# A change to a kernel

A Trainium2 kernel in raw Bass. Each change is traced through the code before it is run; then its result is given, and at the end why.

## The inputs

The reference program's inputs, by name, type and shape:

~~~text
x: float32 [4, 512, 128]
ctx_1024: float32 [4, 32, 128]
mask_BxS2_bk0: bool [4, 32]
mask_BxSxS2_if1: int32 [4, 512, 32]
g_xattn: float32 [4]
g_ffn: float32 [4]
L0_xattn_Wq: float32 [128, 128]
L0_xattn_bq: float32 [128]
L0_xattn_Wk: float32 [128, 128]
L0_xattn_bk: float32 [128]
L0_xattn_Wv: float32 [128, 128]
L0_xattn_bv: float32 [128]
L0_xattn_Wo: float32 [128, 128]
L0_xattn_bo: float32 [128]
L0_ffn_weight: float32 [128, 128]
L0_ffn_bias: float32 [128]
L0_ffn_delta_w: float32 [128, 4]
L0_ffn_delta_act: float32 [1]
L1_xattn_Wq: float32 [128, 128]
L1_xattn_bq: float32 [128]
L1_xattn_Wk: float32 [128, 128]
L1_xattn_bk: float32 [128]
L1_xattn_Wv: float32 [128, 128]
L1_xattn_bv: float32 [128]
L1_xattn_Wo: float32 [128, 128]
L1_xattn_bo: float32 [128]
L1_ffn_Wr: float32 [128, 8]
L1_ffn_br: float32 [8]
L1_ffn_W1: float32 [8, 128, 512]
L1_ffn_b1: float32 [8, 512]
L1_ffn_g1: float32 [8, 512]
L1_ffn_be1: float32 [8, 512]
L1_ffn_W2: float32 [8, 512, 128]
L1_ffn_b2: float32 [8, 128]
L1_ffn_g2: float32 [8, 128]
L1_ffn_be2: float32 [8, 128]
L2_xattn_ln1_g: float32 [128]
L2_xattn_ln1_b: float32 [128]
L2_xattn_ln2_g: float32 [128]
L2_xattn_ln2_b: float32 [128]
L2_xattn_Wq: float32 [128, 1024]
L2_xattn_Wkv: float32 [128, 2048]
L2_xattn_Wo: float32 [1024, 128]
L2_ffn_w_ln1: float32 [128]
L2_ffn_Wq: float32 [128, 1024]
L2_ffn_Wkva: float32 [128, 48]
L2_ffn_Wkvb: float32 [16, 512]
L2_ffn_Wo: float32 [1024, 128]
L2_ffn_w_ln2: float32 [128]
L2_ffn_Wgate: float32 [128, 8]
L2_ffn_expert_bias: float32 [8]
L2_ffn_Wg: float32 [8, 128, 64]
L2_ffn_Wu: float32 [8, 128, 64]
L2_ffn_Wd: float32 [8, 64, 128]
L2_ffn_sWg: float32 [1, 128, 64]
L2_ffn_sWu: float32 [1, 128, 64]
L2_ffn_sWd: float32 [1, 64, 128]
L3_xattn_rms_scale: float32 [128]
L3_xattn_q_w: float32 [4, 128, 32]
L3_xattn_kv_w: float32 [2, 1, 128, 32]
L3_xattn_out_w: float32 [4, 32, 128]
L3_ffn_gate_w: float32 [64, 128]
L3_ffn_gate_bias: float32 [64]
L3_ffn_eg_w: float32 [64, 64, 128]
L3_ffn_eu_w: float32 [64, 64, 128]
L3_ffn_ed_w: float32 [64, 128, 64]
L3_ffn_sg_w: float32 [128, 128]
L3_ffn_su_w: float32 [128, 128]
L3_ffn_sd_w: float32 [128, 128]
~~~

## The kernel

This version passes the check below. Parts that the changes do not touch are left out, as marked.

~~~python
import concourse.bass as bass
from concourse import mybir
from collections import namedtuple
from contextlib import ExitStack
from itertools import chain
import numpy as np
FP32 = mybir.dt.float32
BF16 = mybir.dt.bfloat16
I32 = mybir.dt.int32
ALU = mybir.AluOpType
ACT = mybir.ActivationFunctionType
AX = mybir.AxisListType
P = 128
B, S, D = 4, 512, 128
T = S // P
K = 32
NK2 = S + K
# ... lines 18 to 21 left out
H2, HD2 = 16, 64
PAIRS = H2 * HD2 // P
LAT, ROPE, NOPE = 16, 32, 32
# ... lines 25 to 38 left out
def flamingo_kernel(nc, a, at, early_at, out):
    with ExitStack() as ctx:
        sem_sets = ([], [])
        def sems(parity, names, behind=None):
            first = behind.end if behind else 0
# ... lines 44 to 50 left out
        def sb(name, shape, dt=FP32):
            return ctx.enter_context(nc.sbuf_tensor(name, shape, dt))
        psum = ctx.enter_context(nc.psum_tensor("psum", [P, 8 * 512], FP32))
        def bank(i, n=1):
            return psum[:, 512 * i:512 * (i + n)]
        def chained(eng, sem, start=0):
            count = [start]
            def link(instruction):
                count[0] += 1
                instruction.then_inc(sem, 1)
                eng.wait_ge(sem, count[0])
            return link
# ... lines 63 to 72 left out
        def resident(name, *shape):
            offset, rows = at[name]
# ... lines 75 to 78 left out
        def early(name, *shape):
            offset, rows = early_at[name]
            return part(region_b, offset, [rows, *shape])
        ident, causal, fold32 = resident("ident", P), resident("causal", P), resident("fold32", 32)
# ... lines 83 to 96 left out
        wq2, wkv2, wo2 = resident("wq2", H2 * HD2), resident("wkv2", 2 * H2 * HD2), resident("wo2", PAIRS, D)
# ... lines 98 to 161 left out
        xn = sb("xn", [P, T, D])
        xnt = sb("xnt", [P, S])
        big = part(region_c, 0, [P, T, 512])
        pt = sb("pt", [P, 2, 512])
        red = sb("red", [P, T * H1])
        red2 = sb("red2", [P, T * H1])
        qtt = part(region_b, 0, [P, PAIRS, S])
        turned_f = part(region_a, 0, [P, 4, T, S])
        krot = part(region_a, 4 * T * S, [P, S])
        ktt = part(region_a, 5 * H2 * HD2, [P, PAIRS, NK2])
        kvt = sb("kvt", [P, NK2 + K])
        vtok = part(region_a, 0, [P, 5, H2 * HD2])
        aot = part(region_c, 0, [P, PAIRS, S])
        rows2 = sb("rows2", [P, 3 * 2 * NK2])
        prob2 = part(rows2, 0, [P, 3, 2 * NK2])
        turned = sb("turned", [P, 2 * 2 * T * 256])
        turned2 = part(turned, 0, [P, 4, T, 256])
# ... lines 179 to 196 left out
        ctx2 = pt
        kctx = sb("kctx", [P, 2 * PAIRS, K])
        nmax = sb("nmax", [P, T * H2])
        psum_of = sb("psum_of", [P, T * H2])
        rinv = sb("rinv", [P, T * H2])
# ... lines 202 to 209 left out
        gsum = sb("gsum", [P, T])
# ... lines 211 to 226 left out
        set_m = record(stats=stats, mv=mv, rstd=rstd, rtmp=rtmp, rstd2=rstd2, xn=xn, xnt=xnt, m8=m8, lg=lg, lge=lge, comb=comb,
                       gsum=gsum)
        set_f = record(stats=sb("stats_f", [P, T, 6]), mv=sb("mv_f", [P, T, 2]), rstd=sb("rstd_f", [P, T]),
                       rtmp=sb("rtmp_f", [P, T]), rstd2=sb("rstd2_f", [P, T]), xn=xn_f, xnt=xnt_f, m8=sb("m8_f", [P, T, 8]),
                       lg=sb("lg_f", [P, T, 8]), lge=sb("lge_f", [P, T, 8]), comb=sb("comb_f", [P, T, 8]),
                       gsum=sb("gsum_f", [P, T]))
# ... lines 233 to 235 left out
        def over(ap, axis, shape):
            return ap.unsqueeze(axis).broadcast_to(shape)
# ... lines 238 to 273 left out
        def load_weights(sp, names, sem):
            lo, hi = at[names[0]][0], at[names[1]][0]
# ... lines 276 to 440 left out
        NORM = ("stat", "mv", "rstd", "xn", "xt", "xnt")
        LOADS = ("load0", "load1", "load2", "load3")
        def norm_stats(dve, s, src, w, n=0):
# ... lines 444 to 519 left out
        def front(s, b, bk):
# ... lines 521 to 672 left out
            def vector(dve):
# ... lines 674 to 699 left out
                mx, rs = red[:, 0:T], red2[:, 0:T]
# ... lines 701 to 740 left out
                nc.vector.tensor_tensor(acc_f, bk.rearrange("p (t d) -> p t d", t=T),
                                        over(fb0[:, :], 1, [P, T, D]), ALU.add).then_inc(s.taken, 1)
# ... lines 743 to 750 left out
                for n in range(T + 2):
                    if n < T:
                        yield 23 + n
                        dve.wait_ge(s.made, made[f"sc1_{n}"])
                        nc.vector.tensor_tensor(heads(n), bk.rearrange("p (g k) -> p g k", k=K),
                                                over(cap1[:, n, :], 1, [P, H1, K]), ALU.min).then_inc(s.taken, 1)
                        dve.wait_ge(s.taken, made[f"sc1_{n}"])
                        nc.vector.tensor_reduce(red[:, H1 * n:H1 * (n + 1)], heads(n), AX.X, ALU.max).then_inc(s.maxed, 1)
                    if n >= 2:
# ... lines 760 to 763 left out
                        nc.vector.reciprocal(red2[:, H1 * t:H1 * (t + 1)], red[:, H1 * t:H1 * (t + 1)]).then_inc(s.rsum, 1)
                for half in range(2):
                    yield 29 + 3 * half
                    rows = slice(2 * half, 2 * half + 2)
                    dve.wait_ge(s.made, made[f"v1_{half}"])
                    nc.vector.tensor_tensor(acc_f[:, rows, :], bk[:, 0:2 * D].rearrange("p (t d) -> p t d", t=2),
                                            over(bo1[:, :], 1, [P, 2, D]), ALU.add).then_inc(s.taken, 1)
# ... lines 771 to 773 left out
            def gpsimd(pool):
# ... lines 775 to 785 left out
                for dst, src in ((kblk1, kt1), (vblk1, vt1)):
                    nc.gpsimd.tensor_tensor(dst[:, :, :], over(src[:, :], 1, [P, H1, K]),
                                            over(hmask1[:, :], 2, [P, H1, K]), ALU.mult).then_inc(s.blk, 1)
                yield 7
                pool.wait_ge(s.kvx, 1)
                for dst, src in ((kblk3, kt3[:, 0, :]), (vblk3, vt3[:, :])):
                    nc.gpsimd.tensor_tensor(dst[:, :, :], over(src, 1, [P, H3, K]),
                                            over(hmask3[:, :], 2, [P, H3, K]), ALU.mult).then_inc(s.blk, 1)
# ... lines 794 to 799 left out
                for n in range(T + 2):
                    yield 23 + n
                    if n < T:
                        pool.wait_ge(s.maxed, n + 1)
                        nc.gpsimd.tensor_tensor(heads(n), heads(n), over(red[:, H1 * n:H1 * (n + 1)], 2, [P, H1, K]),
                                                ALU.subtract).then_inc(s.shifted, 1)
# ... lines 806 to 820 left out
        def moe_1(s, b, w):
# ... lines 822 to 827 left out
            def y_rows(e, t):
                lo = (D + 1) * (t % 2)
                return y_bank(e, t // 2)[:, lo:lo + D + 1]
            def sums(e):
                rows = psum[:, 512 * (3 + 2 * (e % 2)):512 * (5 + 2 * (e % 2))].rearrange("p (h c) -> p h c", h=2)
                return (rows[:, :, 0:2 * (D + 1)].rearrange("p h (t c) -> p h t c", c=D + 1)[:, :, :, D],
                        rows[:, :, 2 * (D + 1):2 * (D + 1) + 2])
            def four(ap):
# ... lines 836 to 873 left out
            def scalar(act):
                act.wait_ge(s.xt, 1)
                nc.scalar.activation(w.xnt[:, :], bank(1), ACT.Copy).then_inc(s.xnt, 1)
                act.wait_ge(s.gshift, 1)
                nc.scalar.activation(w.lge[:, :, 0:8], w.lge[:, :, 0:8], ACT.Exp).then_inc(s.gexp, 1)
                def relu_hidden(e, f):
# ... lines 880 to 882 left out
                    nc.scalar.activation(chunk(hid, e, f), up_bank(FC * e + f), ACT.Relu,
                                         bias=b1_t[:, f, e:e + 1]).then_inc(s.relu, 1)
# ... lines 885 to 890 left out
                for i in range(E8 + 2):
# ... lines 892 to 898 left out
                    if i == 0:
                        act.wait_ge(s.gt, 1)
                        nc.scalar.activation(gate_t, bank(6)[0:E8, :], ACT.Copy).then_inc(s.gts, 1)
# ... lines 902 to 988 left out
            def tensor(pe):
                transpose_tokens(pe, s, w.xn, bank(1))
                pe.wait_ge(s.xnt, 1)
                for t in range(T):
                    mm = nc.tensor.matmul(bank(5)[:, 8 * t:8 * t + 8], w.xnt[:, P * t:P * (t + 1)], wr1[:, :],
                                          start=True, stop=True)
                mm.then_inc(s.logits, 1)
                def gate_rows():
                    pe.wait_ge(s.comb, 1)
                    for t in range(T):
                        mm = nc.tensor.transpose(bank(6)[0:E8, P * t:P * (t + 1)], w.comb[:, t, 0:8], ident[:, :])
# ... lines 1000 to 1005 left out
                def up(e, f):
# ... lines 1007 to 1011 left out
                    nc.tensor.matmul(up_bank(k), w1[:, e, P * f:P * (f + 1)], w.xnt[:, :],
                                     start=True, stop=True).then_inc(s.h, 1)
                def down(e, half):
# ... lines 1015 to 1017 left out
                    if half == 0 and e == 1:
                        pe.wait_ge(s.be, 2)
                    for t in (2 * half, 2 * half + 1):
                        for f in range(FC):
                            nc.tensor.matmul(y_rows(e, t), hid[:, e % 2, S * f + P * t:S * f + P * (t + 1)],
                                             w2[:, FC * e + f, :], start=(f == 0), stop=(f == FC - 1))
                def squares(e):
                    pe.wait_ge(s.total, e + 1)
                    for t in range(T):
                        at_col = 2 * (D + 1) + t % 2
                        mm = nc.tensor.matmul(y_bank(e, t // 2)[:, at_col:at_col + 1],
                                              hsq[:, e % 2, P * t:P * (t + 1)], ones_col, start=True, stop=True)
                    mm.then_inc(s.y, 1)
                for i in range(E8 + 1):
                    if i < E8:
                        up(i, 0)
                        up(i, 1)
                    yield 4 * i
                    if i >= 1:
                        down(i - 1, 0)
                    if i == 0:
                        gate_rows()
                    yield 4 * i + 1
                    if i < E8:
                        up(i, 2)
                        up(i, 3)
                    yield 4 * i + 2
                    if i >= 1:
                        down(i - 1, 1)
# ... lines 1047 to 1079 stand in the diff
                def _(sp):
                    clear_set(sp, 1 - k % 2)
                @block.gpsimd
# ... lines 1083 to 1097 stand in the diff
                    pe.wait_ge(s.xnt, 1)
                    for n, (kind, c) in enumerate(jobs):
                        w = wq2 if kind == "q" else wkv2
                        if n >= 4:
                            pe.wait_ge(s.ev_act if kind == "q" else s.ev_dve, n // 2 - 1)
                        nc.tensor.matmul(bank(n % 4), w[:, P * c:P * (c + 1)], kvt[:, 0:S], start=True,
                                         stop=True).then_inc(s.pq, 1)
                    for c in range(PAIRS):
# ... lines 1106 to 1123 stand in the diff
                            pe.wait_ge(s.ex, 2 * (u - 1))
# ... lines 1125 to 1183 stand in the diff
                            mm = nc.tensor.matmul(bank(0)[:, P * t:P * (t + 1)], aot[:, g, P * t:P * (t + 1)],
                                                  wo2[:, g, :], start=(g == 0), stop=(g == PAIRS - 1))
                    mm.then_inc(s.y, 1)
                @block.scalar
                def _(act):
                    for lo in (S, NK2):
                        nc.scalar.activation(kvt[:, lo:lo + K], kvcs[:, b % 2, :], ACT.Copy)
                    act.wait_ge(s.xt, 1)
                    nc.scalar.activation(kvt[:, 0:S], bank(7), ACT.Identity, bias=lb2[:, 0:1],
                                         scale=lg2[:, 0:1]).then_inc(s.xnt, 1)
                    for c in range(PAIRS):
# ... lines 1195 to 1238 stand in the diff
                    norm_apply(dve, s, 2, w, w.rstd2, w.xn, s.xn, x)
                    for c in range(PAIRS):
                        dve.wait_ge(s.pq, 2 * c + 2)
                        nc.vector.tensor_copy(ktt[:, c, 0:S], bank((2 * c + 1) % 4)).then_inc(s.ev_dve, 1)
                    dve.wait_ge(s.pq, 2 * PAIRS + 1)
                    for j in range(2):
                        lo = 64 * j
# ... lines 1246 to 1279 stand in the diff
        ATTENTION_2F = (*NORM, "pq", "cosm", "sinm", "rot", "lat", "latv", "s", "mx", "ex", "ri", "pn", "ta", "tb", "ca", "cb",
                        "o", "on", "y", "y1")
        def attention_2f(k, b):
            s = sems(k % 2, ATTENTION_2F)
            x, w = xs[b % 3], set_m
            units = PAIRS * T
            LAG = 3
            groups = PAIRS // 2
            def keys(u):
                return P * (u % T + 1)
            def s_bank(u, j):
                return bank(2 * (u % 2) + j)
            def both_scores(u):
                return bank(2 * (u % 2), 2).rearrange("p (j k) -> p j k", j=2)[:, :, 0:keys(u)]
            def rows_of(u):
                return part(rows2, 2 * S * (u % 4), [P, 2, S]) if u % 4 < 3 else part(turned, 0, [P, 2, S])
            def turned_to(u, j):
                p, t = u // T, u % T
                return turned_f[:, 2 * (p % 2) + j, 0:t + 1, P * t:P * (t + 1)]
            def o_bank(p):
                return bank(6 + p // 2 % 2)
            with nc.Block() as block:
                @block.sync
                def _(sp):
                    clear_set(sp, 1 - k % 2)
                @block.gpsimd
                def _(pool):
                    norm_rstd(pool, s, w, LN_EPS)
# ... lines 1308 to 1311 left out
                    for n in range(PAIRS + 1):
                        pool.wait_ge(s.sinm, n + 1)
                        pool.wait_ge(s.cosm, n + 1)
                        dst = krot[:, :] if n == 0 else qtt[:, n - 1, :]
                        nc.gpsimd.tensor_tensor(dst, dst, pt[:, n % 2, :], ALU.add).then_inc(s.rot, 1)
                    for u in range(units):
                        pool.wait_ge(s.ri, u + 1)
                        rows = rows_of(u)[:, :, 0:keys(u)]
                        nc.gpsimd.tensor_tensor(rows, rows, over(rinv[:, 2 * u:2 * u + 2], 2, [P, 2, keys(u)]),
                                                ALU.mult).then_inc(s.pn, 1)
                @block.tensor
                def _(pe):
                    transpose_tokens(pe, s, xn, bank(7))
                    pe.wait_ge(s.xnt, 1)
                    for n in range(PAIRS + 1):
# ... lines 1327 to 1331 left out
                        for j, w in enumerate((wa, wb)):
                            mm = nc.tensor.matmul(bank(2 * (n % 2) + j), w[:, 2 * c:2 * c + 2, :].rearrange("p h k -> p (h k)"),
                                                  xnt[:, :], start=True, stop=True)
                        mm.then_inc(s.pq, 1)
                    for t in range(T):
                        mm = nc.tensor.matmul(bank(6)[:, LAT * t:LAT * (t + 1)], xnt[:, P * t:P * (t + 1)],
                                              mka[:, 0, 32:48], start=True, stop=True)
                    mm.then_inc(s.lat, 1)
                    pe.wait_ge(s.cosm, PAIRS + 1)
                    pe.wait_ge(s.sinm, PAIRS + 1)
                    pe.wait_ge(s.latv, 1)
                    def scores(u):
                        p, t, n = u // T, u % T, keys(u)
                        if u >= 2:
                            pe.wait_ge(s.ex, 2 * (u - 1))
                        if t == 0:
                            pe.wait_ge(s.rot, p + 2)
                        pieces = 1 if t == 0 else 2
                        for h in range(pieces):
                            cols = slice(n // pieces * h, n // pieces * (h + 1))
                            for j in range(2):
                                lo = 64 * j
                                nc.tensor.matmul(s_bank(u, j)[:, cols], qtt[lo:lo + 64, p, P * t:P * (t + 1)],
                                                 krot[lo:lo + 64, cols], start=(h == 0), stop=True, skip_group_check=True)
                        for j in range(2):
                            mm = nc.tensor.matmul(s_bank(u, j)[:, n - P:n], ident_h[:, :], causal_h[:, :],
                                                  start=False, stop=True, skip_group_check=True)
                        mm.then_inc(s.s, 1)
                    def turn(u, j):
                        pe.wait_ge(s.pn, u + 1)
                        if u >= 1:
                            pe.wait_ge(s.ca if j == 0 else s.cb, u)
                        for k in range(u % T + 1):
                            mm = nc.tensor.transpose(bank(4 + j)[:, P * k:P * (k + 1)], rows_of(u)[:, j, P * k:P * (k + 1)],
                                                     ident[:, :])
                        mm.then_inc(s.ta if j == 0 else s.tb, 1)
                    def values(p):
                        pe.wait_ge(s.ca, T * (p + 1))
                        pe.wait_ge(s.cb, T * (p + 1))
                        if p >= 4 and p % 2 == 0:
                            pe.wait_ge(s.on, p // 2 - 1)
                        for k in range(T):
                            for j in range(2):
                                lo = 2 * LAT * (2 * (p % 2) + j)
                                mm = nc.tensor.matmul(o_bank(p)[lo:lo + 2 * LAT, P * k:S], latv[:, k, :],
                                                      turned_f[:, 2 * (p % 2) + j, k, P * k:S],
                                                      start=(k == 0), stop=(k == T - 1), skip_group_check=True)
                        mm.then_inc(s.o, 1)
# ... lines 1380 to 1387 left out
                    pe.wait_ge(s.on, groups)
# ... lines 1389 to 1394 left out
                def _(act):
                    act.wait_ge(s.xt, 1)
                    nc.scalar.activation(xnt[:, :], bank(7), ACT.Copy).then_inc(s.xnt, 1)
                    act.wait_ge(s.lat, 1)
                    nc.scalar.activation(latv[:, :, 0:LAT], bank(6)[:, 0:LAT * T].rearrange("p (t l) -> p t l", l=LAT),
                                         ACT.Copy).then_inc(s.latv, 1)
                    def exps(u):
                        act.wait_ge(s.mx, u + 1)
                        if u >= 4:
                            act.wait_ge(s.ta, u - 3)
                            act.wait_ge(s.tb, u - 3)
                        for j in range(2):
                            nc.scalar.activation(rows_of(u)[:, j, 0:keys(u)], s_bank(u, j)[:, 0:keys(u)], ACT.Exp,
                                                 bias=nmax[:, 2 * u + j:2 * u + j + 1],
                                                 accum_out=psum_of[:, 2 * u + j:2 * u + j + 1]).then_inc(s.ex, 1)
                    def copy_first(u):
                        act.wait_ge(s.ta, u + 1)
                        if u >= 2 * T:
                            act.wait_ge(s.o, u // T - 1)
                        nc.scalar.activation(turned_to(u, 0), bank(4)[:, 0:keys(u)].rearrange("p (k q) -> p k q", q=P),
                                             ACT.Copy).then_inc(s.ca, 1)
                    def copy_heads(g):
                        act.wait_ge(s.o, 2 * (g + 1))
                        nc.scalar.activation(aot[:, g, :], bank(6 + g % 2), ACT.Copy).then_inc(s.on, 1)
# ... lines 1419 to 1426 left out
                def _(dve):
                    norm_stats(dve, s, x, w)
                    norm_apply(dve, s, 2, w, w.rstd2, w.xn, s.xn, x)
                    for n in range(PAIRS + 1):
                        dve.wait_ge(s.pq, n + 1)
                        dst = krot[:, :] if n == 0 else qtt[:, n - 1, :]
                        if n >= 2:
                            dve.wait_ge(s.rot, n - 1)
                        nc.vector.tensor_tensor(dst, bank(2 * (n % 2)), cos2[:, :], ALU.mult).then_inc(s.cosm, 1)
                        nc.vector.tensor_tensor(pt[:, n % 2, :], bank(2 * (n % 2) + 1), sin2[:, :], ALU.mult).then_inc(s.sinm, 1)
                    def row_max(u):
                        dve.wait_ge(s.s, u + 1)
                        nc.vector.tensor_reduce(nmax[:, 2 * u:2 * u + 2], both_scores(u), AX.X, ALU.max,
                                                negate=True).then_inc(s.mx, 1)
                    def reciprocals(u):
                        dve.wait_ge(s.ex, 2 * (u + 1))
                        nc.vector.reciprocal(rinv[:, 2 * u:2 * u + 2], psum_of[:, 2 * u:2 * u + 2]).then_inc(s.ri, 1)
                    def copy_second(u):
                        dve.wait_ge(s.tb, u + 1)
                        if u >= 2 * T:
                            dve.wait_ge(s.o, u // T - 1)
                        nc.vector.tensor_copy(turned_to(u, 1), bank(5)[:, 0:keys(u)].rearrange("p (k q) -> p k q", q=P)).then_inc(s.cb, 1)
# ... lines 1449 to 1470 left out
        def back(s, b, bk, bk_sum, w):
# ... lines 1472 to 1478 left out
            def rows(c):
# ... lines 1480 to 1483 left out
            def tensor(pe):
                def up(name, weights_of, c):
                    free_for(pe, name)
                    nc.tensor.matmul(bk[0:rows(c), :], weights_of, w.xnt[:, :], start=True, stop=True).then_inc(s.made, 1)
# ... lines 1488 to 1499 left out
                pe.wait_ge(s.xn, T)
# ... lines 1501 to 1540 left out
                pe.wait_ge(s.xn, 2 * T)
# ... lines 1542 to 1567 left out
            def scalar(act):
                def silu(c):
                    act.wait_ge(s.made, made[f"g{c}"])
                    nc.scalar.activation(hsb_m[0:rows(c), :], bk[0:rows(c), :], ACT.Silu).then_inc(s.taken, 1)
                yield 3
                act.wait_ge(s.made, made["xt2"])
                nc.scalar.activation(w.xnt[:, :], bk, ACT.Copy).then_inc(s.taken, 1)
                yield 5
                act.wait_ge(s.gshift, 1)
                nc.scalar.activation(w.lge[:, :, 0:8], w.lge[:, :, 0:8], ACT.Exp).then_inc(s.gexp, 1)
# ... lines 1578 to 1582 left out
                nc.scalar.activation(gate3t_m[:, 0, :], bk[0:96, :], ACT.Copy).then_inc(s.taken, 1)
# ... lines 1584 to 1595 left out
            def vector(dve):
# ... lines 1597 to 1655 left out
                mx, rs = red[:, 0:g], red2[:, 0:g]
# ... lines 1657 to 1687 left out
        def load_experts_3(sp, s):
            loads = (s.load0, s.load1, s.load2, s.load3)
            for c in range(CH3):
                if c >= 4:
                    sp.wait_ge(loads[c % 4], 48 * (c // 4))
                lo = ed3_lo + 4 * D * c
# ... lines 1694 to 1897 left out
def kernel(**inputs):
# ... lines 1899 to 1910 left out
    rows = np.arange(P)
    def wide(m):
        return np.asarray(m).reshape(m.shape[0], -1)
    def row(v):
        return np.broadcast_to(v.reshape(1, -1), (P, v.size))
# ... lines 1916 to 1990 left out
~~~

## The check

Each version is built for the chip and then run in the instruction-level simulator with its race detector on. The run must end, and the outputs must be finite and agree with the reference within bounds. A version can fail by a data race, a semaphore race, a deadlock, NaN or inf, wrong values, a read of memory that it has not written, or a refusal by the build. The simulator fills memory that was never written with NaN and refuses most reads of bytes that still belong to an earlier tile.

## Change 1, to the kernel above

~~~diff
--- before.py
+++ after.py
@@ -1047,33 +1047,50 @@
                         squares(i - 1)
                     yield 4 * i + 3
             return record(tensor=tensor, vector=vector, scalar=scalar, gpsimd=gpsimd)
-        ATTENTION_2 = (*NORM, "pq", "ev_act", "ev_dve", "vq", "s", "mx", "ex", "ri", "pna", "pnb", "pnc", "ta", "tb", "tc", "ca",
-                       "cb", "cc", "o", "oc", "on", "zero", "y")
+        ATTENTION_2 = (*NORM, "pq", "ev_act", "ev_dve", "cx", "cx_copied", "cx_max", "v", "v_act", "v_dve", "s", "mx", "dve", "shifted",
+                       "cx_exp", "ex", "ri", "pn", "pc", "t", "ca", "cb", "cc", "o", "oc", "on", "zero", "y")
         def attention_2(k, b):
             s = sems(k % 2, ATTENTION_2)
             x, w = xs[b % 3], set_m
             units = PAIRS * T
-            LAG = 2
-            def main_bank(u, j):
-                return 3 * (u % 2) + 2 * j
-            def ctx_bank(u):
-                return 3 * (u % 2) + 1
-            def scores_of(u, j):
-                lo = 1536 * (u % 2) + (NK2 + 448) * j
-                return psum[:, lo:lo + NK2]
+            steps = units // 2
+            last_rows = (xn[:, :, :].rearrange("p t d -> p (t d)"), xnt[:, :])
+            def s_bank(u, j):
+                return bank(2 * (u % 2) + j)
             def both_scores(u):
-                lo = 1536 * (u % 2)
-                return bass.AP(psum, lo, [[8 * 512, P], [NK2 + 448, 2], [1, NK2]])
-            def heads_of(u, j):
-                return prob2[:, u % 3, NK2 * j:NK2 * (j + 1)]
-            def keys_of(u, j):
-                lo = (NK2 + K) * j
-                return prob2[:, u % 3, lo:lo + S]
-            def ctx_of(u):
-                return prob2[:, u % 3, S:S + 2 * K]
-            def turned_to(u, j):
-                p, t = u // T, u % T
-                return turned2[:, 2 * (t // 2) + j, :, P * (t % 2):P * (t % 2) + P]
+                return bank(2 * (u % 2), 2).rearrange("p (j k) -> p j k", j=2)
+            def row(u, j):
+                return rows2[:, 1024 * (u % 4) + 512 * j:1024 * (u % 4) + 512 * (j + 1)] if u % 4 < 3 else last_rows[j]
+            def ctx_rows(n):
+                return aot[:, n // 2, 4 * K * (n % 2):4 * K * (n % 2 + 1)]
+            def turned_to(n, i):
+                return turned2[:, 2 * (n % 2) + i % 2, :, P * (i // 2):P * (i // 2 + 1)]
+            def place(n, i):
+                return 4 * n + i + n // 2
+            def ctx_place(p):
+                return 9 * p + 8
+            def turn_bank(at_place):
+                return bank(4 + at_place % 3)
+            def wait_copied(pe, at_place):
+                p, r = at_place // 9, at_place % 9
+                done = 2 * (2 * p + r // 4) + r % 4 // 2 + 1
+                if r == 8:
+                    pe.wait_ge(s.cc, p + 1)
+                elif r % 2 == 0:
+                    pe.wait_ge(s.ca, done)
+                else:
+                    pe.wait_ge(s.cb, done)
+            def v_bank(n):
+                return bank(4 + n % 4)
+            def v_evict(copy, n):
+                k, half = n // 2, n % 2
+                if n < 8:
+                    return copy(vtok[:, k, 512 * half:512 * (half + 1)], v_bank(n))
+                for j in range(2):
+                    lo = K * j
+                    mm = copy(vtok[lo:lo + K, 4, 512 * half:512 * (half + 1)].rearrange("k (c j d) -> k c j d", j=2, d=HD2)[:, :, j, :],
+                              v_bank(n)[lo:lo + K, :].rearrange("k (c j d) -> k c j d", j=2, d=HD2)[:, :, j, :])
+                return mm
             jobs = [(kind, c) for c in range(PAIRS) for kind in ("q", "k")]
             with nc.Block() as block:
                 @block.sync
@@ -1083,15 +1100,21 @@
                 def _(pool):
                     nc.gpsimd.memset(vtok[0:2 * K, 4, :], 0.0).then_inc(s.zero, 1)
                     norm_rstd(pool, s, w, LN_EPS)
-                    for u in range(units):
+                    pool.wait_ge(s.cx_copied, T)
+                    def normalise(u):
                         pool.wait_ge(s.ri, u + 1)
-                        for j, done in ((0, s.pna), (1, s.pnb)):
-                            row = keys_of(u, j)
-                            nc.gpsimd.tensor_tensor(row, row, rinv[:, 2 * u + j:2 * u + j + 1].broadcast_to([P, S]),
-                                                    ALU.mult).then_inc(done, 1)
-                        row = ctx_of(u).rearrange("p (j k) -> p j k", j=2)
-                        nc.gpsimd.tensor_tensor(row, row, over(rinv[:, 2 * u:2 * u + 2], 2, [P, 2, K]),
-                                                ALU.mult).then_inc(s.pnc, 1)
+                        for j in range(2):
+                            nc.gpsimd.tensor_tensor(row(u, j), row(u, j), rinv[:, 2 * u + j:2 * u + j + 1].broadcast_to([P, S]),
+                                                    ALU.mult).then_inc(s.pn, 1)
+                    for n in range(steps):
+                        four = ctx_rows(n).rearrange("p (h k) -> p h k", k=K)
+                        pool.wait_ge(s.mx, 2 * n + 2)
+                        nc.gpsimd.tensor_tensor(four, four, over(nmax[:, 4 * n:4 * n + 4], 2, [P, 4, K]),
+                                                ALU.add).then_inc(s.shifted, 1)
+                        normalise(2 * n)
+                        normalise(2 * n + 1)
+                        nc.gpsimd.tensor_tensor(four, four, over(rinv[:, 4 * n:4 * n + 4], 2, [P, 4, K]),
+                                                ALU.mult).then_inc(s.pc, 1)
                 @block.tensor
                 def _(pe):
                     transpose_tokens(pe, s, xn, bank(7))
@@ -1106,18 +1129,13 @@
                         mm = nc.tensor.matmul(bank(6)[:, K * c:K * (c + 1)], wkv2[:, P * c:P * (c + 1)], kvt[:, S:NK2],
                                               start=True, stop=True)
                     mm.then_inc(s.pq, 1)
-                    for n in range(10):
-                        k, half = n // 2, n % 2
-                        rows = P if k < 4 else 2 * K
-                        tokens = kvt[:, P * k:P * k + rows]
-                        if n >= 2:
-                            pe.wait_ge(s.vq, n - 1)
-                        nc.tensor.matmul(bank(4 + n % 2)[0:rows, :], tokens,
-                                         wkv2[:, H2 * HD2 + 512 * half:H2 * HD2 + 512 * (half + 1)],
-                                         start=True, stop=True).then_inc(s.pq, 1)
                     pe.wait_ge(s.ev_act, PAIRS)
                     pe.wait_ge(s.ev_dve, PAIRS + 1)
-                    pe.wait_ge(s.vq, 10)
+                    for t in range(T):
+                        for p in range(PAIRS):
+                            mm = nc.tensor.matmul(bank(4 + t)[:, 2 * K * p:2 * K * (p + 1)], qtt[:, p, P * t:P * (t + 1)],
+                                                  kctx[:, 2 * p:2 * p + 2, :], start=True, stop=True)
+                        mm.then_inc(s.cx, 1)
                     def scores(u):
                         p, t = u // T, u % T
                         if u >= 2:
@@ -1125,59 +1143,71 @@
                         for half in range(2):
                             for j in range(2):
                                 lo = 64 * j
-                                nc.tensor.matmul(bank(main_bank(u, j))[:, 256 * half:256 * (half + 1)],
-                                                 qtt[lo:lo + 64, p, P * t:P * (t + 1)],
-                                                 ktt[lo:lo + 64, p, 256 * half:256 * (half + 1)], start=True, stop=True)
-                        if u >= 3:
-                            pe.wait_ge(s.cc, u - 2)
-                        both = bank(ctx_bank(u)).rearrange("p (a k) -> p a k", k=K)[:, 0:16:15, :]
-                        nc.tensor.matmul(both, qtt[:, p, P * t:P * (t + 1)], kctx[:, 2 * p:2 * p + 2, :],
-                                         start=True, stop=True).then_inc(s.s, 1)
-                    def turn(u, j):
-                        pe.wait_ge(s.pna if j == 0 else s.pnb, u + 1)
-                        if j == 1:
-                            pe.wait_ge(s.ca, u + 1)
-                        elif u >= 1:
-                            pe.wait_ge(s.cb, u)
+                                mm = nc.tensor.matmul(s_bank(u, j)[:, 256 * half:256 * (half + 1)],
+                                                      qtt[lo:lo + 64, p, P * t:P * (t + 1)],
+                                                      ktt[lo:lo + 64, p, 256 * half:256 * (half + 1)], start=True, stop=True)
+                        mm.then_inc(s.s, 1)
+                    def turn(n):
+                        for i in range(4):
+                            u, j = 2 * n + i // 2, i % 2
+                            pe.wait_ge(s.pn, 2 * u + j + 1)
+                            if place(n, i) >= 3:
+                                wait_copied(pe, place(n, i) - 3)
+                            for k in range(T):
+                                mm = nc.tensor.transpose(turn_bank(place(n, i))[:, P * k:P * (k + 1)],
+                                                         row(u, j)[:, P * k:P * (k + 1)], ident[:, :])
+                            mm.then_inc(s.t, 1)
+                    def turn_ctx(p):
+                        pe.wait_ge(s.pc, 2 * (p + 1))
+                        wait_copied(pe, ctx_place(p) - 3)
+                        for t in range(T):
+                            mm = nc.tensor.transpose(turn_bank(ctx_place(p))[0:2 * K, P * t:P * (t + 1)],
+                                                     aot[:, p, 2 * K * t:2 * K * (t + 1)], ident[:, :])
+                        mm.then_inc(s.t, 1)
+                    def values(n):
+                        p, half = n // 2, n % 2
+                        pe.wait_ge(s.ca, 2 * (n + 1))
+                        pe.wait_ge(s.cb, 2 * (n + 1))
+                        if p >= 1 and half == 0:
+                            pe.wait_ge(s.on, p)
                         for k in range(T):
-                            mm = nc.tensor.transpose(bank(6)[:, P * k:P * (k + 1)], keys_of(u, j)[:, P * k:P * (k + 1)],
-                                                     ident[:, :])
-                        mm.then_inc(s.ta if j == 0 else s.tb, 1)
-                    def turn_ctx(u):
-                        pe.wait_ge(s.pnc, u + 1)
-                        pe.wait_ge(s.ex, 2 * min(u + 2, units))
-                        nc.tensor.transpose(bank(ctx_bank(u + 1))[0:2 * K, P:2 * P], ctx_of(u), ident[:, :]).then_inc(s.tc, 1)
-                    def values(p, half, first):
-                        if first:
-                            pe.wait_ge(s.ca, T * p + 2 * half + 2)
-                            pe.wait_ge(s.cb, T * p + 2 * half + 2)
-                            if p >= 1 and half == 0:
-                                pe.wait_ge(s.on, p)
-                        for k in ((0, 1) if first else (2, 3)):
                             for j in range(2):
                                 lo = HD2 * j
-                                mm = nc.tensor.matmul(bank(7)[lo:lo + HD2, 256 * half:256 * (half + 1)],
-                                                      vtok[:, k, P * p + lo:P * p + lo + HD2], turned2[:, 2 * half + j, k, :],
-                                                      start=(half == 0 and k == 0), stop=(k == 3), skip_group_check=True)
-                        if not first:
-                            mm.then_inc(s.o, 1)
+                                nc.tensor.matmul(bank(7)[lo:lo + HD2, 256 * half:256 * (half + 1)],
+                                                 vtok[:, k, P * p + lo:P * p + lo + HD2], turned2[:, 2 * half + j, k, :],
+                                                 start=(half == 0 and k == 0), stop=(k == T - 1), skip_group_check=True)
                     def context(p):
-                        pe.wait_ge(s.cc, T * (p + 1))
+                        pe.wait_ge(s.cc, p + 1)
                         nc.tensor.matmul(bank(7), vtok[0:2 * K, 4, P * p:P * (p + 1)], ctx2[0:2 * K, p % 2, :],
                                          start=False, stop=True, skip_group_check=True).then_inc(s.oc, 1)
-                    for step in range(units + 5):
-                        v = step - 4
-                        if step >= 8 and step % 4 == 0:
-                            context(step // T - 2)
-                        if step < units:
-                            scores(step)
-                        if LAG <= step < units + LAG:
-                            turn(step - LAG, 0)
-                            turn_ctx(step - LAG)
-                        if 0 <= v < units:
-                            values(v // T, v % T // 2, v % 2 == 0)
-                        if LAG <= step < units + LAG:
-                            turn(step - LAG, 1)
+                    scores(0)
+                    scores(1)
+                    for n in range(10):
+                        k, half = n // 2, n % 2
+                        rows = P if k < 4 else 2 * K
+                        if n < 4:
+                            pe.wait_ge(s.cx_copied, n + 1)
+                            pe.wait_ge(s.cx_max, n + 1)
+                        else:
+                            pe.wait_ge(s.v_act if n % 2 == 0 else s.v_dve, n // 2 - 1)
+                        nc.tensor.matmul(v_bank(n)[0:rows, :], kvt[:, P * k:P * k + rows],
+                                         wkv2[:, H2 * HD2 + 512 * half:H2 * HD2 + 512 * (half + 1)],
+                                         start=True, stop=True).then_inc(s.v, 1)
+                    for n in range(1, steps + 2):
+                        if n < steps:
+                            scores(2 * n)
+                            scores(2 * n + 1)
+                        if n == 1:
+                            pe.wait_ge(s.v_act, 5)
+                            pe.wait_ge(s.v_dve, 5)
+                        if n >= 2:
+                            values(n - 2)
+                            if n % 2 == 1:
+                                context(n // 2 - 1)
+                        if n <= steps:
+                            turn(n - 1)
+                            if n % 2 == 0:
+                                turn_ctx(n // 2 - 1)
                     pe.wait_ge(s.on, PAIRS)
                     for t in range(T):
                         for g in range(PAIRS):
@@ -1195,44 +1225,49 @@
                         act.wait_ge(s.pq, 2 * c + 1)
                         nc.scalar.activation(qtt[:, c, :], bank((2 * c) % 4), ACT.Copy,
                                              scale=float(HD2) ** -0.5).then_inc(s.ev_act, 1)
-                    for n in range(8):
-                        k, half = n // 2, n % 2
-                        act.wait_ge(s.pq, 2 + 2 * PAIRS + n)
-                        nc.scalar.activation(vtok[:, k, 512 * half:512 * (half + 1)], bank(4 + n % 2),
-                                             ACT.Copy).then_inc(s.vq, 1)
-                    act.wait_ge(s.zero, 1)
-                    for half in range(2):
-                        act.wait_ge(s.pq, 10 + 2 * PAIRS + half)
+                    for t in range(T):
+                        act.wait_ge(s.cx, t + 1)
+                        nc.scalar.activation(aot[:, :, 2 * K * t:2 * K * (t + 1)], bank(4 + t).rearrange("p (a k) -> p a k", k=2 * K),
+                                             ACT.Copy).then_inc(s.cx_copied, 1)
+                    def exps(u):
+                        act.wait_ge(s.mx, u + 1)
+                        if u >= 4:
+                            act.wait_ge(s.t, place((u - 4) // 2, 2 * (u % 2) + 1) + 1)
                         for j in range(2):
-                            lo = K * j
-                            mm = nc.scalar.activation(
-                                vtok[lo:lo + K, 4, 512 * half:512 * (half + 1)].rearrange("k (c j d) -> k c j d", j=2, d=HD2)[:, :, j, :],
-                                bank(4 + half)[lo:lo + K, :].rearrange("k (c j d) -> k c j d", j=2, d=HD2)[:, :, j, :], ACT.Copy)
-                        mm.then_inc(s.vq, 1)
-                    def exps(u, j):
-                        act.wait_ge(s.mx, u + 1)
-                        if j == 0 and u >= 3:
-                            act.wait_ge(s.tb, u - 2)
-                            act.wait_ge(s.tc, u - 2)
-                        nc.scalar.activation(heads_of(u, j), scores_of(u, j), ACT.Exp, bias=nmax[:, 2 * u + j:2 * u + j + 1],
-                                             accum_out=psum_of[:, 2 * u + j:2 * u + j + 1]).then_inc(s.ex, 1)
-                    def copy_first(u):
-                        act.wait_ge(s.ta, u + 1)
-                        if u >= T:
-                            act.wait_ge(s.o, u // 2 - 1)
-                        nc.scalar.activation(turned_to(u, 0), bank(6).rearrange("p (k q) -> p k q", q=P),
+                            nc.scalar.activation(row(u, j), s_bank(u, j), ACT.Exp, bias=nmax[:, 2 * u + j:2 * u + j + 1],
+                                                 accum_out=psum_of[:, 2 * u + j:2 * u + j + 1]).then_inc(s.ex, 1)
+                    def ctx_exps(n):
+                        act.wait_ge(s.shifted, n + 1)
+                        nc.scalar.activation(ctx_rows(n), ctx_rows(n), ACT.Exp).then_inc(s.cx_exp, 1)
+                    def copy_turned(n, i):
+                        act.wait_ge(s.t, place(n, i) + 1)
+                        nc.scalar.activation(turned_to(n, i), turn_bank(place(n, i)).rearrange("p (k q) -> p k q", q=P),
                                              ACT.Copy).then_inc(s.ca, 1)
                     def copy_heads(p):
                         act.wait_ge(s.oc, p + 1)
                         nc.scalar.activation(aot[:, p, :], bank(7), ACT.Copy).then_inc(s.on, 1)
-                    for step in range(units + 5):
-                        if step >= 8 and step % 4 == 0:
-                            copy_heads(step // T - 2)
-                        if LAG <= step < units + LAG:
-                            copy_first(step - LAG)
-                        if step < units:
-                            exps(step, 0)
-                            exps(step, 1)
+                    def evict(dst, src):
+                        return nc.scalar.activation(dst, src, ACT.Copy)
+                    exps(0)
+                    for n in range(0, 10, 2):
+                        act.wait_ge(s.v, n + 1)
+                        if n == 8:
+                            act.wait_ge(s.zero, 1)
+                        v_evict(evict, n).then_inc(s.v_act, 1)
+                    ctx_exps(0)
+                    exps(1)
+                    for n in range(1, steps + 3):
+                        if n >= 4 and n % 2 == 0:
+                            copy_heads(n // 2 - 2)
+                        if n < steps:
+                            exps(2 * n)
+                            ctx_exps(n)
+                        if n <= steps:
+                            copy_turned(n - 1, 0)
+                        if n < steps:
+                            exps(2 * n + 1)
+                        if n <= steps:
+                            copy_turned(n - 1, 2)
                 @block.vector
                 def _(dve):
                     norm_stats(dve, s, x, w)
@@ -1246,34 +1281,56 @@
                         mm = nc.vector.tensor_copy(kctx[lo:lo + 64, j:2 * PAIRS:2, :],
                                                    bank(6)[lo:lo + 64, 0:K * PAIRS].rearrange("p (c k) -> p c k", k=K))
                     mm.then_inc(s.ev_dve, 1)
+                    for t in range(T):
+                        dve.wait_ge(s.cx, t + 1)
+                        nc.vector.tensor_reduce(red[:, H2 * t:H2 * (t + 1)], bank(4 + t).rearrange("p (h k) -> p h k", k=K),
+                                                AX.X, ALU.max, negate=True).then_inc(s.cx_max, 1)
+                    dve.wait_ge(s.cx_max, T)
+                    link = chained(dve, s.dve)
                     def row_max(u):
+                        p, t = u // T, u % T
+                        of_main = gsum[:, 2 * (u % 2):2 * (u % 2) + 2]
                         dve.wait_ge(s.s, u + 1)
-                        nc.vector.tensor_reduce(nmax[:, 2 * u:2 * u + 2], both_scores(u), AX.X, ALU.max,
-                                                negate=True).then_inc(s.mx, 1)
+                        link(nc.vector.tensor_reduce(of_main, both_scores(u), AX.X, ALU.max, negate=True))
+                        nc.vector.tensor_tensor(nmax[:, 2 * u:2 * u + 2], of_main, red[:, H2 * t + 2 * p:H2 * t + 2 * p + 2],
+                                                ALU.min).then_inc(s.mx, 1)
+                    def ctx_sums(n):
+                        dve.wait_ge(s.cx_exp, n + 1)
+                        link(nc.vector.tensor_reduce(red2[:, 4 * n:4 * n + 4], ctx_rows(n).rearrange("p (h k) -> p h k", k=K),
+                                                     AX.X, ALU.add))
                     def reciprocals(u):
+                        both = slice(2 * u, 2 * u + 2)
                         dve.wait_ge(s.ex, 2 * (u + 1))
-                        nc.vector.reciprocal(rinv[:, 2 * u:2 * u + 2], psum_of[:, 2 * u:2 * u + 2]).then_inc(s.ri, 1)
-                    def copy_second(u):
-                        dve.wait_ge(s.tb, u + 1)
-                        if u >= T:
-                            dve.wait_ge(s.o, u // 2 - 1)
-                        nc.vector.tensor_copy(turned_to(u, 1), bank(6).rearrange("p (k q) -> p k q", q=P)).then_inc(s.cb, 1)
-                    def copy_context(u):
-                        p, t = u // T, u % T
-                        dve.wait_ge(s.tc, u + 1)
+                        link(nc.vector.tensor_tensor(psum_of[:, both], psum_of[:, both], red2[:, both], ALU.add))
+                        nc.vector.reciprocal(rinv[:, both], psum_of[:, both]).then_inc(s.ri, 1)
+                    def copy_turned(n, i):
+                        dve.wait_ge(s.t, place(n, i) + 1)
+                        nc.vector.tensor_copy(turned_to(n, i), turn_bank(place(n, i)).rearrange("p (k q) -> p k q", q=P)).then_inc(s.cb, 1)
+                    def copy_ctx(p):
+                        dve.wait_ge(s.t, ctx_place(p) + 1)
                         if p >= 2:
                             dve.wait_ge(s.oc, p - 1)
-                        nc.vector.tensor_copy(ctx2[0:2 * K, p % 2, P * t:P * (t + 1)],
-                                              bank(ctx_bank(u + 1))[0:2 * K, P:2 * P]).then_inc(s.cc, 1)
-                    for step in range(units + 4):
-                        if LAG + 1 <= step < units + LAG + 1:
-                            copy_second(step - LAG - 1)
-                        if 1 <= step <= units:
-                            reciprocals(step - 1)
-                        if step < units:
-                            row_max(step)
-                        if LAG <= step < units + LAG:
-                            copy_context(step - LAG)
+                        nc.vector.tensor_copy(ctx2[0:2 * K, p % 2, :], turn_bank(ctx_place(p))[0:2 * K, :]).then_inc(s.cc, 1)
+                    for n in range(steps + 1):
+                        if n < steps:
+                            row_max(2 * n)
+                            row_max(2 * n + 1)
+                        if n == 0:
+                            for v in range(1, 10, 2):
+                                dve.wait_ge(s.v, v + 1)
+                                if v == 9:
+                                    dve.wait_ge(s.zero, 1)
+                                v_evict(nc.vector.tensor_copy, v).then_inc(s.v_dve, 1)
+                        if n < steps:
+                            ctx_sums(n)
+                            reciprocals(2 * n)
+                        if n >= 1:
+                            copy_turned(n - 1, 1)
+                            copy_turned(n - 1, 3)
+                        if n < steps:
+                            reciprocals(2 * n + 1)
+                        if n >= 1 and n % 2 == 0:
+                            copy_ctx(n // 2 - 1)
                     dve.wait_ge(s.y, 1)
                     nc.vector.scalar_tensor_tensor(out=x[:, :, :], in0=bank(0).rearrange("p (t d) -> p t d", t=T),
                                                    scalar=gate[:, 0, 2:3], in1=x[:, :, :], op0=ALU.mult, op1=ALU.add)
~~~

### Trace

1. Hunks in order.
- Hunk 1: new semaphore list, `steps = 16`, new maps. `s_bank` uses banks 0-3, `turn_bank` 4-6, `v_bank` 4-7. `row` uses `rows2` plus `xn`/`xnt`, and `ctx_rows` lives in `aot`.
- Hunk 2: Pool shifts context scores, normalises rows, scales context (`shifted`, `pn`, `pc`).
- Hunk 3: PE context scores into banks 4-7 (`cx`); the value projection moves later.
- Hunk 4: PE scores, turn, turn_ctx, values, context and the new step loop.
- Hunk 5: ACT copies banks 4-7 to `aot`, then runs exps, ctx_exps and even copies.
- Hunk 6: DVE takes maxima of banks 4-7 into `red`, then sums, reciprocals, odd copies and copy_ctx.

2. Shapes. `units` = 32 and `steps` = 16. `row` ends at 1024*2+1024 = 3072 of `rows2`'s 3264. `red` needs 16*4 = 64 columns. It is `T * H1` wide, and `heads(n)` takes a bank as `(g k)` with k=32 and a broadcast of H1, so H1 is 16 and the width is 64. `red2[:, 4*n:4*n+4]` ends at 64. `gsum` has 4 columns and `of_main` uses 0-1 and 2-3. `turned2` is 4*4*256 = 4096, its whole buffer. All fit.

3. Are `xn` and `xnt` free when they become the rows of u=3? `transpose_tokens(pe, s, xn, bank(7))` reads `xn`, and ACT passes `act.wait_ge(s.xt, 1)` before any exps. The normalised result goes to `kvt`, so `xnt` has no other reader in the printed lines of this block. Both are written by `exps(3)` before Pool and PE read them.

4. Context scores. For each t, eight matmuls write 64 columns each, filling bank 4+t. Bank 6 held the `kctx` source, closed by `pe.wait_ge(s.ev_dve, PAIRS + 1)`. Bank 7 held the transposed input, closed by `pe.wait_ge(s.xnt, 1)`. `mm.then_inc(s.cx, 1)` is on the last matmul, and the Trainium skill's TensorE page says matmuls complete in program order.

5. Who reads bank 4+t? ACT: `act.wait_ge(s.cx, t + 1)`, then a copy of the whole `bank(4 + t)` into `aot`. DVE: `dve.wait_ge(s.cx, t + 1)`, then `tensor_reduce` over the whole `bank(4 + t)`. Does anything order these two reads? ACT waits on no DVE semaphore in that loop. DVE waits on no `cx_copied` there; its `dve.wait_ge(s.cx_max, T)` concerns its own increments. Both are released by the same value, at t=0 `cx` = 1 and at t=3 `cx` = 4, on all 128 partitions. If ACT has finished its `qtt` evictions and DVE its `kctx` copies, which PE required before the first `cx`, both engines are idle and start together. The Trainium skill's PSUM page says ScalarE reading with VectorE reading in one bank and quadrant is a collision, reads against reads included. This suspicion stays open as an unordered PSUM bank conflict.

6. Value projection. n=0..3 wait for `cx_copied` and `cx_max` at n+1, so PE writes after both readers. n=4 waits `v_act` 1 (n=0 gone); n=9 waits `v_dve` 3 (n=1, 3, 5 gone). Even banks go to ACT and odd to DVE, so these readers never share a bank. The memset of `vtok[0:2 * K, 4, :]` is ordered by `zero` on both engines for n=8 and 9.

7. Softmax dataflow. `nmax` is the min of two negated maxima, with `gsum` made visible by `link`. Pool waits `mx` 2n+2 and `cx_copied` 4, then adds `nmax[:, 4n:4n+4]`, whose order (t, j) matches `ctx_rows(n)`: `aot[:, p, 64t + 32j]`. ACT waits `shifted`, and DVE waits `cx_exp`. `psum_of` receives the context sum through another `link` before the reciprocal. Pool's final multiply follows `ri` = 2n+2, which lies behind `cx_exp` on DVE. Sound.

8. Turn slots. `place` is 9p+i, then 9p+4+i, with the context at 9p+8; PE increments `t` in that order. n=0: places 0,1,2 use banks 4,5,6, free because of `pe.wait_ge(s.v_act, 5)` and `v_dve` 5. Place 3 waits `ca` 1 (place 0). Place 8 waits `cb` 3, which is place 5 (n=1, i=1). Place 11 waits `cc` 1. In the last pair place 71 waits for place 68, `cb` 31. Each agrees with its copier.

9. Overwrites. `exps(4)` waits `t` at place(0,1)+1 = 2, both transposes of u=0. `copy_turned(2, 0)` rewrites the half read by `values(0)`; `turn(2)` is issued in PE trip 3 after `values(0)` in trip 2, and `t` carries that order. `ctx2` at p=2 waits `oc` 1. `copy_heads(0)` overwrites `aot[:, 0, :]` after `oc` 1, which follows `turn_ctx(0)` on PE. `s.o` is never incremented, and no line of the new block waits for it.

10. Deadlock by hand. Start: DVE maxima 0 and 1 release `exps(0)` and Pool; PE's v matmuls are drained by ACT evens and DVE odds; ACT then meets `shifted` 1. Middle, trip 4: `scores(8)` needs `ex` 14, from `exps(6)` of ACT trip 3. `values(2)` needs `on` 1, first in ACT's trip 4, fed by `context(0)` in PE trip 3, fed by `copy_ctx(0)` in DVE trip 2. `turn(3)` needs `pn` 16, from `reciprocals(7)` of DVE trip 3. Last: PE trip 17 runs `values(15)` and `context(7)`; ACT trip 18 runs `copy_heads(7)`, giving `on` 8. No cycle.

11. Accumulation in bank 7. `values(2p)` with k=0 starts both 64-partition halves, clearing the bank's bits there; half 1 then overwrites clean columns and `context` adds. `on` p protects the next start. Score matmuls start without accumulation, so clears lose nothing.

12. Weighing. Values, waits, shapes and slots close. The one fault is step 5: ACT and DVE read banks 4-7 with one shared release and nothing between them. The engines being free at the first `cx` makes overlap likely. Whether the detector counts two reads of a bank as a conflict is the uncertain part; by the chip's rule it is one. The forecast is a PSUM bank conflict at the first context-score bank.

Verdict before the run: it fails with a data race (chance of passing: 45 in 100).

### Result

The version failed with a data race.

~~~text
PsumBankConflict: PSUM bank conflict (core 0): Activation READ(psum) and the earlier DVE READ(psum) both use PSUM bank 4, partitions 0-31, and nothing orders them: the earlier instruction is DVE instruction #491 and engine Activation is only synchronized with DVE instructions through #490.
Prior Instruction I-3577 : DVE TensorReduce wait:S[odd_9]>=1 out=[dt.float32@red_set:[[64, 128], [1, 16]]] in=[dt.float32@psum_set+2048:[[4096, 128], [32, 16], [1, 32]]] op=AluOpType.max axis=AxisListType.X negate=True  update:S[odd_11]++1
Current Instruction I-3283 : ACT Activation wait:S[odd_9]>=1 out=[dt.float32@region_c_set:[[4096, 128], [512, 8], [1, 64]]] in=[dt.float32@psum_set+2048:[[4096, 128], [1, 512]], 0, 1, 0] func=ActivationFunctionType.Copy  update:S[odd_10]++1
~~~

## Trying a fix

Step 5 found it: the message's DVE TensorReduce (#491) and Activation copy in bank 4 both wait only on odd_9 (`cx`). One reader must follow the other; `cx_copied` already counts ACT's copies, so DVE waiting on it orders all four banks and keeps PE's write transitively.

~~~diff
--- before.py
+++ after.py
@@ -1283,5 +1283,5 @@
                     mm.then_inc(s.ev_dve, 1)
                     for t in range(T):
-                        dve.wait_ge(s.cx, t + 1)
+                        dve.wait_ge(s.cx_copied, t + 1)
                         nc.vector.tensor_reduce(red[:, H2 * t:H2 * (t + 1)], bank(4 + t).rearrange("p (h k) -> p h k", k=K),
                                                 AX.X, ALU.max, negate=True).then_inc(s.cx_max, 1)
~~~

Each maximum now starts after ACT's copy of the same bank, and that copy waited for `cx`, so the matmuls are ordered too. ACT's four copies wait only on PE, which needs no maximum before the fourth `cx`; no cycle arises. Counts and space stay as they were. The remaining risk is a later fault, in the turn slots or the reused rows, that this conflict hid; the hand check of those found none. Chance of passing: 85 in 100.

The patched version passed the check.

The pass confirms that DVE waiting on `cx_copied` leaves no unordered reads of banks 4-7 for the check; the patched version was not run on a chip. The patch cures the fault. It gives up the overlap of copy and maximum within one bank; DVE may still reduce bank 4+t while ACT copies the next. PE's own `cx_copied` waits are now implied by `cx_max`.

## Why change 1 failed

The deciding rule comes from the message and from the Trainium skill's PSUM page: two engines may not access one bank and quadrant at once, two reads included.

Before the change the context scores lay beside the main scores. DVE took the maximum over both and raised `mx`, and ACT's `exps` waited for `mx`, so the two reads were ordered. The change gave ACT a copy that needs no maximum.

A chip would be harmed too whenever the reads overlap: the same page measured this pairing as `PSUM_COLLISION`, status 1004, with mostly wrong data in the colliding reads. This kernel on a chip: not run.

The trace in hindsight. The forecast was right, and step 5 decided it. Step 2 inferred a `red` width of 64, and the message prints `[64, 128]` for it. The result settles step 12's doubt whether the detector counts two reads of a bank: it does. The pass of the patched version supports steps 6 to 11, which closed waits, slots and values, in the simulator only.

To carry over. When a change lets two engines access one PSUM bank in the same 32-partition quadrant, check that something orders the two accesses, because two reads that overlap in time there also collide.
